# A change to a kernel

A Trainium2 kernel in raw Bass. Each change is traced through the code before it is run; then its result is given, and at the end why.

## The inputs

From the reference program:

~~~python
kernel_name = 'mk_gnn_preln_d1_gnn_r8_358d78'
_drawn_inputs = setup_inputs
def setup_inputs(seed: int=0):
    np.random.seed(seed)
    _w = jnp.asarray
    def _rec_inputs():
        import jax
        import jax.numpy as jnp
        _gk = jax.random.key(seed)
        x = -4.129e-05 + 1 * jax.random.normal(jax.random.fold_in(_gk, 1), (6250, 128), jnp.float32)
        src = jax.random.randint(jax.random.fold_in(_gk, 2), (200000,), 0, 6250, jnp.int32)
        dst = jax.random.randint(jax.random.fold_in(_gk, 3), (200000,), 0, 6250, jnp.int32)
        _o = jnp.argsort(dst, stable=True)
        src = src[_o]
        dst = dst[_o]
        edge_type_16 = jax.random.randint(jax.random.fold_in(_gk, 12), (200000,), 0, 16, jnp.int32)
        return (x, src, dst, edge_type_16)
    x, src, dst, edge_type_16 = _rec_inputs()
    def _L0_gnn_setup():
        import jax, jax.numpy as jnp
        import numpy as np
        N_NODES = 6250
        N_REL = 16
        EMB = 128
        N_BASES = 16
        N_EDGES = 125000
        key = jax.random.key(seed)
        ks = jax.random.split(key, 9)
        src = jax.random.randint(ks[0], (N_EDGES,), 0, N_NODES)
        rel = jax.random.randint(ks[1], (N_EDGES,), 0, N_REL)
        dst = jax.random.randint(ks[2], (N_EDGES,), 0, N_NODES)
        embeddings = jax.random.normal(ks[3], (N_NODES, EMB), dtype=jnp.float32)
        tokeys = jax.random.normal(ks[4], (EMB, EMB), dtype=jnp.float32) / np.sqrt(EMB)
        toqueries = jax.random.normal(ks[5], (EMB, EMB), dtype=jnp.float32) / np.sqrt(EMB)
        relations = jax.random.normal(ks[6], (N_REL, EMB), dtype=jnp.float32)
        comps = jax.random.normal(ks[7], (N_REL, N_BASES), dtype=jnp.float32) / np.sqrt(N_BASES)
        bases_w = jax.random.normal(ks[8], (N_BASES, EMB, EMB), dtype=jnp.float32) / np.sqrt(EMB)
        return {'src': src, 'rel': rel, 'dst': dst, 'embeddings': embeddings, 'tokeys': tokeys, 'toqueries': toqueries, 'relations': relations, 'comps': comps, 'bases_w': bases_w}
    _L0_gnn_all = _L0_gnn_setup()
    _L0_gnn_in = {k: v for k, v in _L0_gnn_all.items() if k in ('tokeys', 'toqueries', 'relations', 'comps', 'bases_w')}
    del _L0_gnn_all
    return {'x': x, 'src': src, 'dst': dst, 'edge_type_16': edge_type_16, 'L0_gnn_tokeys': _L0_gnn_in['tokeys'], 'L0_gnn_toqueries': _L0_gnn_in['toqueries'], 'L0_gnn_relations': _L0_gnn_in['relations'], 'L0_gnn_comps': _L0_gnn_in['comps'], 'L0_gnn_bases_w': _L0_gnn_in['bases_w']}
def setup_inputs(seed=0):
    import zlib
    import numpy as np
    out = dict(_drawn_inputs(seed))
    spreads = {}
    factors = {}
    for name, (base, spread) in spreads.items():
        noise = np.random.default_rng([zlib.crc32(name.encode()), seed]).standard_normal(out[name].shape)
        drawn = base * np.exp(spread * noise) if base else spread * noise
        out[name] = jnp.asarray(drawn.astype(out[name].dtype))
    for name, factor in factors.items():
        out[name] = (out[name] * factor).astype(out[name].dtype)
    return out
~~~

## The kernel

This version passes the check below. Parts that the changes do not touch are left out, as marked.

~~~python
from contextlib import ExitStack
import concourse.bass as bass
from concourse import mybir
from concourse.alu_op_type import AluOpType as ALU
ACT = mybir.ActivationFunctionType
AX = mybir.AxisListType
F32 = mybir.dt.float32
F16 = mybir.dt.float16
BF16 = mybir.dt.bfloat16
I32 = mybir.dt.int32
P = 128
EMB = 128
EPS = 1e-5
def program(nc, x, src, dst, rel, tokeys, toqueries, relations, comps, bases_w, out):
    N = x.shape[0]
    E = src.shape[0]
    R = relations.shape[0]
    NBASE = comps.shape[1]
    assert R == 16 and NBASE == 16 and x.shape[1] == EMB
    NB = -(-N // P)
    LASTN = N - (NB - 1) * P
    EP = 125
    NCOL = E // EP
    TC = 32
    NCH = NCOL // TC
    assert E == EP * NCOL and NCOL == NCH * TC
    WIN = 80
    G = 36
    BCAP = G * P
    STRIDE = 2 * BCAP
# ... lines 31 to 34 left out
    NS = 2 * NBP
# ... lines 36 to 38 left out
    TOP = (NS - 1) * STRIDE
    NREC = -(-(TOP + E + 2 * BCAP) // (8 * WIN)) * 8 * WIN
    assert NREC % P == 0 and TOP % P == 0
    HOLE = int(2 * BIG) + 1
    SENT = HOLE << 11
    ZROWS = max(N, HOLE + 1) * R + 2 * R
    EK = EP // 16 * 16
    Z = nc.dram_tensor("Z_messages", (ZROWS, EMB), F32, kind="Internal").ap()
    stream = nc.dram_tensor("bucket_streams", (NREC // P, P), F32, kind="Internal").ap()
    flat = stream.rearrange("(o a) p -> o (a p)", o=1)
    by_window = stream.rearrange("a p -> (a p)").rearrange("(a w) -> a w", w=WIN)
    with ExitStack() as ctx:
        def sb(name, shape, dt):
            return ctx.enter_context(nc.sbuf_tensor(name, shape, dt))
# ... lines 53 to 58 left out
        Gbuf = [arena[:, p * G * EMB:(p + 1) * G * EMB].rearrange("p (k i) -> p k i", k=G) for p in range(2)]
# ... lines 60 to 62 left out
        raw = [stage[0:EP, k * NCOL:(k + 1) * NCOL].bitcast(I32) for k in range(5)]
# ... lines 64 to 118 left out
        POSI = sb("POSI", [NS, 1], I32)
# ... lines 120 to 122 left out
        IDXW = [sb(f"IDXW{p}", [NS, 1], I32) for p in range(2)]
# ... lines 124 to 129 left out
        QI = sb("QI", [P, 2], I32)
# ... lines 131 to 139 left out
        zrow = sb("zrow", [2 * R, EMB], F32)
        NT = sb("NT", [NB, 17], F32)
        NTI = sb("NTI", [NB, 2], I32)
        ROWI = sb("ROWI", [1, 7 * NB + 1], I32)
        PM = sb("PM", [P, G], F32)
        LOHI = sb("LOHI", [P, 2 * NB], F32)
        NX = sb("NX", [NB, 2, P], F32)
        upto16 = sb("upto16", [NB, NB], F32)
        PARI = sb("PARI", [NB, 2], I32)
# ... lines 149 to 154 stand in the diff
        RRF = sb("RRF", [P, G], BF16)
        OHR = [sb(f"OHR{p}", [P, G, R], BF16) for p in range(2)]
        WC = sb("WC", [P, 6, P], F32)
        W3 = sb("W3", [P, 2, P], BF16)
        CX = sb("CX", [P, P], F32)
        VR = sb("VR", [P, 8, R], F32)
        ORD = sb("ORD", [P, G, 4, R], BF16)
        RS = sb("RS", [P, 8, R], F32)
# ... lines 163 to 165 left out
        O = [sb(f"O{p}", [P, EMB], F32) for p in range(2)]
        small = M2[0:EP, 0:4, :, :].rearrange("p k x r -> p (k x r)")
        gen_bucket, gen_bw = small[:, 0:NB], small[:, 64:64 + NB]
        gen_r, gen_we = small[:, 128:128 + R], small[:, 160:161]
        gen_node = PR[0][0:EP, :]
        gen_nodeT = HT[0][:, 0:EP]
        gen_rows = SO[0:EP, 0:EMB]
        gen_idx = RI[0:EP, 0:1]
# ... lines 174 to 180 stand in the diff
        s = {n: sem("s_" + n) for n in names}
        zst = [s["zst0"], s["zst1"]]
        rl = [s["rl0"], s["rl1"]]
        gat = [s["gat0"], s["gat1"]]
        land = [s[f"land{k}"] for k in range(4)]
        GROUP = 8
        PACED = FLOOR - 1
        FIRSTK = 1
        group_tiles = [range(max(FIRSTK, GROUP * q), min(GROUP * (q + 1), PACED)) for q in range(4)]
# ... lines 190 to 195 stand in the diff
            return ap.unsqueeze(1).broadcast_to([ap.shape[0], n, *ap.shape[1:]])
        def pairs(ap):
            return ap.rearrange("p (c two) -> p c two", two=2)
        def over_pairs(ap, n):
            return ap.unsqueeze(2).broadcast_to([ap.shape[0], ap.shape[1], n, 2])
        NCOUNT = bank[7][0:NS, 0:1]
        S8M = bank[0][0:EP, 0:NG * NS]
        BTM = bank[1][0:EP, 0:NG * NS]
# ... lines 204 to 209 left out
        def run_steps(eng, step, last):
            for i in range(4):
                step(i, i % 2)
            with eng.Fori(2, (NB - 1) // 2) as j:
# ... lines 214 to 217 left out
        def dyn(i):
            return not isinstance(i, int)
        block = ctx.enter_context(nc.Block())
        @block.sync
        def _(sp):
# ... lines 223 to 236 left out
            sp.dma_start(Z[(HOLE - 1) * R:(HOLE + 1) * R, :], zrow[:, :]).then_inc(s["zrow"], 16)
            sp.wait_ge(s["marks_sb"], 1)
            sp.dma_start(stream[STRIDE // P:(1 + NB) * STRIDE // P, :].rearrange("(b s) p -> b (s p)", s=STRIDE // P)[:, 0:G * P], marks).then_inc(s["marks_st"], 16)
            sp.dma_start(stream[(NS - NB) * STRIDE // P:(NS - 1) * STRIDE // P, :].rearrange("(b s) p -> b (s p)", s=STRIDE // P)[:, 0:G * P],
                         marks[0:NB - 1, :]).then_inc(s["marks_st"], 16)
            sp.dma_start(stream[TOP // P - 1:TOP // P, :], marks[0:1, 0:P]).then_inc(s["marks_st"], 16)
            def store_z(i, par, skip, n=P):
                zr = Z[bass.ds(i * (P * R) + skip * R, n * R), :].rearrange("(p r) i -> p (r i)", r=R)
# ... lines 245 to 248 left out
            with sp.Fori(0, LOW) as j:
                store_z(j * 2, 0, 0)
                store_z(j * 2 + 1, 1, 0)
            with sp.Fori(LOW, (NB - 1) // 2) as j:
# ... lines 253 to 255 left out
            sp.wait_ge(s["scat"], NCH * 16)
            sp.wait_ge(s["nt_row"], 1)
            bad = sp.value_load(ROWI[0:1, 3 * NB:3 * NB + 1], min_val=0, max_val=16 * NB)
            with sp.If(bad < 1):
                def join(b, half):
                    at = sp.value_load(ROWI[0:1, bass.ds(b + (3 + half) * NB + 1, 1)], min_val=0, max_val=TOP + E + P)
                    sp.dma_start(flat[:, bass.ds(at, BCAP)], flat[:, bass.ds((NS - 1 - half * NBP - b) * STRIDE, BCAP)])\
                        .then_inc(s["join"], 16)
# ... lines 264 to 270 stand in the diff
                        join(b + 1, 0)
                        sp.wait_ge(s["join"], b * 32 + 32)
                        sp.sem_inc(s["sp_go"], 1)
                        join(b + 1, 1)
                    if dyn(b) or b >= 2:
# ... lines 276 to 281 stand in the diff
                        sp.wait_ge(s["join"], 32)
# ... lines 283 to 293 stand in the diff
                sp.wait_ge(zst[0], 64 * ((NB + 1) // 2))
                sp.wait_ge(zst[1], 64 * (NB // 2))
                for k, a in enumerate((src, dst, rel)):
                    sp.dma_start(raw[k], ev(a)).then_inc(s["g_edges"], 16)
                sp.wait_ge(s["g_out"], 1)
                sp.dma_start(out[0:(NB - 1) * P, :].rearrange("(b p) i -> p b i", p=P), X[:, 0:NB - 1, :])\
                    .then_inc(s["g_stored"], 16)
                sp.dma_start(out[(NB - 1) * P:N, :], X[0:LASTN, NB - 1, :]).then_inc(s["g_stored"], 16)
                sp.wait_ge(s["g_stored"], 32)
        @block.gpsimd
        def _(pool):
# ... lines 305 to 321 left out
            g.iota(PARI[:, 0:1], [[0, 1]], base=0, channel_multiplier=1)
            g.memset(epsc[:], EPS)
            g.iota(POSI[:], [[0, 1]], base=TOP, channel_multiplier=-STRIDE)
# ... lines 325 to 345 left out
            for p in range(2):
                g.memset(Gbuf[p], 0.0).then_inc(s["marks_sb"], 1)
            def chunk_counts(i, par):
# ... lines 349 to 351 left out
                g.tensor_tensor(POS[:, bass.ds(i + 1, 1)], POS[:, bass.ds(i, 1)], COUNT[:, bass.ds(i, 1)], ALU.add)\
                    .then_inc(s["pos"], 1)
            def window_index(i, par):
                if dyn(i) or i >= 2:
                    pool.wait_ge(s["scat"], i * 16 - 16)
                g.tensor_copy(IDXW[par][:], POS[:, bass.ds(i, 1)]).then_inc(s["idxw"], 1)
            def scatter(i, par):
# ... lines 359 to 364 left out
                pool.sem_inc(s["pool_go"], 1)
                g.indirect_dma_start(by_window, bass.IndirectOffsetOnAxis(IDXW[par][:, 0:1], 1), REC[par][:], None)\
# ... lines 367 to 385 left out
            bad = pool.value_load(ROWI[0:1, 3 * NB:3 * NB + 1], min_val=0, max_val=16 * NB)
            with pool.If(bad < 1):
                def gather(b, par, turn):
                    last = not dyn(b) and b == NB - 1
                    n = pool.value_load(ROWI[0:1, bass.ds(b, 1)], min_val=FLOOR, max_val=G)
                    pool.wait_ge(s["idx"], b + 1)
                    if dyn(b) or b >= 2:
                        pool.wait_ge(s["acc"], b - 1)
                        pool.wait_ge(s["shared"], b - 1)
                    pool.sem_inc(s["pool_go"], 1)
                    def tile(k):
                        g.indirect_dma_start(Gbuf[par][:, k, :], None, Z, bass.IndirectOffsetOnAxis(IDX[turn][:, k:k + 1], 0))\
                            .then_inc(land[k // GROUP] if last and k < PACED else gat[par], 16)
                    def tail(k):
                        with pool.If(n > k):
                            tile(k)
# ... lines 402 to 408 stand in the diff
                gather(1, 1, 1)
                with pool.Fori(0, (NB - 3) // 4) as j:
                    for k in range(2, 6):
                        gather(j * 4 + k, k % 2, k % 4)
                for b in range(2 + (NB - 3) // 4 * 4, NB):
                    gather(b, b % 2, b % 4)
            with pool.If(bad > 0):
                with pool.Fori(0, NCOL) as t:
                    pool.wait_ge(s["g_idx"], t + 1)
                    pool.sem_inc(s["pool_go"], 1)
                    g.indirect_dma_start(gen_rows, None, Z, bass.IndirectOffsetOnAxis(gen_idx, 0))\
                        .then_inc(s["g_rows"], 16)
        @block.vector
        def _(dve):
            v = nc.vector
            cnt = {}
            def chain(ins, name):
                cnt[name] = cnt.get(name, 0) + 1
                ins.then_inc(s[name], 1)
                dve.wait_ge(s[name], cnt[name])
            dve.wait_ge(s["edges_in"], 96)
            SRC, DST, REL, A, B = raw
            v.tensor_scalar(A, SRC, 7, None, ALU.logical_shift_right).then_inc(s["edges_done"], 1)
            chain(v.tensor_scalar(B, SRC, P - 1, None, ALU.bitwise_and), "edge")
            chain(v.tensor_scalar(SRC, DST, 1, None, ALU.logical_shift_right), "edge")
# ... lines 434 to 446 left out
            def bucket_onehot(i, par):
# ... lines 448 to 451 left out
                v.tensor_tensor(OHB[par][:].rearrange("p t (c two) -> p t c two", two=2), over_b(pairs(iotaB[:]), TC),
                                over_pairs(q2[:, bass.ds(i * TC, TC), :], NBP // 2), ALU.is_equal).then_inc(s["ohb"], 1)
# ... lines 454 to 485 left out
            def payload(i, par, k):
# ... lines 487 to 489 left out
                v.tensor_tensor(PAY[par][:, :, k, :].rearrange("p t (c two) -> p t c two", two=2),
                                OHB[par][:].rearrange("p t (c two) -> p t c two", two=2),
                                over_pairs(half[:, bass.ds(i * TC, TC), :], NBP // 2), ALU.mult).then_inc(s["pay"], 1)
# ... lines 493 to 512 left out
            def ranks(i):
# ... lines 514 to 516 left out
                v.tensor_tensor(RK2[:], RK16[:].unsqueeze(2).broadcast_to([EP, TC, 2]), LOC[:, bass.ds(i * TC, TC)].unsqueeze(2).broadcast_to([EP, TC, 2]),
# ... lines 518 to 546 left out
            v.tensor_tensor(ENDS[:, 0:1], POS[:, NCH:NCH + 1], POS[:, 0:1], ALU.subtract).then_inc(s["ends"], 1)
# ... lines 548 to 550 left out
            chain(v.tensor_copy(NT[:, 0:1], bank[0][0:NB, 0:1]), "nt")
            chain(v.tensor_scalar(NT[:, 4:5], bank[0][0:NB, 1:2], 1.0, None, ALU.min), "nt")
            col = lambda k: NT[:, k:k + 1]
            chain(v.tensor_scalar(NTI[:, 0:1], col(0), float(P - 1), None, ALU.add), "nt")
            chain(v.tensor_scalar(NTI[:, 1:2], NTI[:, 0:1], 7, 7, ALU.logical_shift_right, ALU.logical_shift_left), "nt")
            chain(v.tensor_tensor(col(5), NTI[:, 1:2], col(0), ALU.subtract), "nt")
            chain(v.tensor_scalar(col(7), PARI[:, 0:1], 0.0, None, ALU.is_equal), "nt")
            chain(v.tensor_tensor(col(5), col(5), col(7), ALU.mult), "nt")
            chain(v.tensor_tensor(col(5), col(5), col(0), ALU.add), "nt")
            chain(v.tensor_scalar(col(7), col(5), 1.0 / 16.0, None, ALU.mult), "nt")
            dve.wait_ge(s["nt_total"], 1)
            chain(v.tensor_copy(col(8), bank[0][0:NB, 2:3]), "nt")
            chain(v.scalar_tensor_tensor(out=col(9), in0=col(7), scalar=-16.0, in1=col(8), op0=ALU.mult, op1=ALU.add), "nt")
            chain(v.tensor_scalar(NTI[:, 0:1], col(9), float(P - 1), None, ALU.add), "nt")
            chain(v.tensor_scalar(NTI[:, 1:2], NTI[:, 0:1], 7, None, ALU.logical_shift_right), "nt")
            chain(v.tensor_scalar(col(15), NTI[:, 1:2], float(TOP // P - 1), None, ALU.add), "nt")
            chain(v.tensor_scalar(col(10), NTI[:, 1:2], float(P), None, ALU.mult), "nt")
            chain(v.tensor_tensor(col(11), col(9), col(10), ALU.subtract), "nt")
            chain(v.tensor_tensor(col(12), col(11), col(0), ALU.add), "nt")
            chain(v.tensor_scalar(NTI[:, 0:1], col(12), float(P - 1), None, ALU.add), "nt")
            chain(v.tensor_scalar(NTI[:, 1:2], NTI[:, 0:1], 7, None, ALU.logical_shift_right), "nt")
            chain(v.tensor_copy(col(16), NTI[:, 1:2]), "nt")
            chain(v.tensor_scalar(col(1), col(16), 1.0, float(FLOOR), ALU.add, ALU.max), "nt")
# ... lines 574 to 579 stand in the diff
            chain(v.tensor_tensor(col(4), col(4), col(5), ALU.max), "nt")
            chain(v.tensor_scalar(col(5), ENDS[0:NB, 0:1], float(P), None, ALU.is_lt), "nt")
            chain(v.tensor_tensor(col(4), col(4), col(5), ALU.max), "nt")
            chain(v.tensor_scalar(col(13), col(9), float(TOP), None, ALU.add), "nt")
            chain(v.tensor_tensor(col(14), col(13), ENDS[0:NB, 0:1], ALU.add), "nt")
            chain(v.tensor_copy(NX[:, 0, :], col(11).broadcast_to([NB, P])), "nt")
            chain(v.tensor_copy(NX[:, 1, :], col(12).broadcast_to([NB, P])), "nt")
            dve.wait_ge(s["nt_mm"], 1)
            v.tensor_copy(LOHI[:], bank[7][:, 352:352 + 2 * NB]).then_inc(s["x3"], 1)
            v.tensor_copy(ROWI[:], bank[7][0:1, 0:7 * NB + 1]).then_inc(s["nt_row"], 1)
            dve.wait_ge(s["nt_row"], 1)
            bad = dve.value_load(ROWI[0:1, 3 * NB:3 * NB + 1], min_val=0, max_val=16 * NB)
            with dve.If(bad < 1):
                def records(b):
                    dve.wait_ge(s["rl_t"], b + 1)
                    if dyn(b) or b >= 1:
                        dve.wait_ge(s["dec"], b * 2)
                        dve.wait_ge(s["idx"], b)
                    v.tensor_copy(RI[:], bank[3][:, 0:G]).then_inc(s["ri"], 1)
                def tables(b, par):
                    dve.wait_ge(s["ri"], b + 1)
                    if dyn(b) or b >= 1:
                        dve.wait_ge(s["rrf"], b)
                    v.tensor_scalar(NLI[:, 0, :], RI[:], 127, None, ALU.bitwise_and).then_inc(s["dec"], 1)
                    v.tensor_scalar(NLI[:, 1, :], RI[:], 7, R - 1, ALU.logical_shift_right, ALU.bitwise_and)\
                        .then_inc(s["dec"], 1)
                    v.tensor_scalar(INV[:], PM[:], LOHI[:, bass.ds(b, 1)], None, ALU.is_lt).then_inc(s["inv"], 1)
                    dve.wait_ge(s["inv"], b * 2 + 1)
                    v.scalar_tensor_tensor(out=INV[:], in0=PM[:], scalar=LOHI[:, bass.ds(b + NB, 1)], in1=INV[:],
                                           op0=ALU.is_ge, op1=ALU.add).then_inc(s["inv"], 1)
                    dve.wait_ge(s["dec"], b * 2 + 2)
                    dve.wait_ge(s["inv"], b * 2 + 2)
                    if dyn(b) or b >= 1:
                        dve.wait_ge(s["ohn"], b)
                        dve.wait_ge(s["ohr"], b)
                    v.tensor_copy(NLF[:], NLI[:, 0, :]).then_inc(s["nlf"], 1)
                    v.scalar_tensor_tensor(out=RRF[:], in0=INV[:], scalar=float(R), in1=NLI[:, 1, :], op0=ALU.mult, op1=ALU.add)\
                        .then_inc(s["rrf"], 1)
                    dve.wait_ge(s["nlf"], b + 1)
                    dve.wait_ge(s["rrf"], b + 1)
                    if dyn(b) or b >= 2:
                        dve.wait_ge(s["ow"], b * 9 - 9)
                        dve.wait_ge(s["ord"], b - 1)
                    v.tensor_tensor(OHR[par][:], over_b(iotaP[:, 0:R], G), over_t(RRF[:], R), ALU.is_equal)\
# ... lines 624 to 633 stand in the diff
                    if dyn(b) or b >= 1:
                        dve.wait_ge(s["cx"], b)
                    for h in range(2):
                        v.tensor_tensor(own8[:, 4 * h:4 * h + 4, :], bank[h][:, :].rearrange("p (t n) -> p t n", t=4),
                                        over_t(T8[:, 4 * h:4 * h + 4], P), ALU.mult).then_inc(s["cm"], 1)
                    dve.wait_ge(s["cm"], b * 2 + 2)
                    if dyn(b) or b >= 1:
                        dve.wait_ge(s["cs"], b)
                    v.tensor_copy(VR[:], V[:, bass.ds(b, 1), :].broadcast_to([P, 8, R])).then_inc(s["vr"], 1)
                    v.tensor_reduce(CX[:], own8.rearrange("p t n -> p n t"), AX.X, ALU.add).then_inc(s["cx"], 1)
                def weights(b, par):
                    dve.wait_ge(s["cs"], b + 1)
# ... lines 646 to 654 left out
                    link(v.tensor_tensor(WC[:, 4, :], WC[:, 3, :], W3[:, 0, :], ALU.subtract), 6)
                    link(v.tensor_copy(W3[:, 1, :], WC[:, 4, :]), 7)
                    link(v.tensor_tensor(WC[:, 5, :], WC[:, 4, :], W3[:, 1, :], ALU.subtract), 8)
# ... lines 658 to 660 left out
                    if dyn(b) or b >= 1:
                        dve.wait_ge(s["lk"], b * 5)
                    for h in range(2):
                        half = slice(64 * h, 64 * h + 64)
                        v.scalar_tensor_tensor(out=BD[half, h, :], in0=W3[half, 0, :], scalar=X3[half, 0:1],
                                               in1=WC[half, 1, :], op0=ALU.mult, op1=ALU.add).then_inc(s["bd"], 1)
                def weighted_onehot(b, par):
                    if dyn(b) or b >= 1:
                        dve.wait_ge(s["acc"], b)
                    for k in range(5):
                        dve.wait_ge(s["lk"], b * 5 + k + 1)
                        for h in range(2 if k < 4 else 1):
                            n = 8 * k + 4 * h
                            v.tensor_tensor(OW[:, n:n + 4, :], OHN[par][:, n:n + 4, :],
                                            bank[LKB[k % 2][h]][:, :].rearrange("p (t n) -> p t n", t=4), ALU.mult)\
                                .then_inc(s["ow"], 1)
                def finish(b, par):
                    dve.wait_ge(s["acc"], b + 1)
                    if dyn(b) or b >= 2:
                        dve.wait_ge(ost[par], out_total(b))
# ... lines 681 to 691 stand in the diff
                    if dyn(b) or b + 1 < NB:
                        tables(b + 1, 1 - par)
                    if dyn(b) or 1 <= b:
                        finish(b - 1, 1 - par)
                    if dyn(b) or b < NB:
                        weighted_onehot(b, par)
                stored = {}
                out_total = lambda b: stored["o"]
                for p in range(2):
                    dve.wait_ge(zst[p], 64 * ((NB + 1 - p) // 2))
                v.tensor_copy(iotaP, iotaN[:]).then_inc(s["iota_p"], 1)
                v.memset(BD[:], 0.0).then_inc(s["iota_p"], 1)
                identt = identf[:].rearrange("p (t r) -> p t r", r=R)
                v.tensor_reduce(CX[:, 0:R], identt.rearrange("p t r -> p r t"), AX.X, ALU.add).then_inc(s["masks"], 1)
                v.tensor_reduce(T8[:], identt, AX.X, ALU.add).then_inc(s["masks"], 1)
                dve.wait_ge(s["masks"], 2)
                v.tensor_copy(RS[:], over_b(CX[:, 0:R], 8)).then_inc(s["iota_p"], 1)
                v.tensor_tensor(X3[:], T8[:, 0:3], T8[:, 4:7], ALU.add).then_inc(s["iota_p"], 1)
# ... lines 710 to 724 stand in the diff
                chain(v.tensor_scalar(raw[3], raw[0], P - 1, None, ALU.bitwise_and), "g_prep")
                chain(v.tensor_copy(gen_nloc, raw[3]), "g_prep")
                chain(v.tensor_scalar(raw[3], raw[1], 12, 1, ALU.logical_shift_right, ALU.logical_shift_left), "g_prep")
                chain(v.tensor_tensor(raw[4], raw[1], raw[3], ALU.add), "g_prep")
                chain(v.tensor_scalar(raw[4], raw[4], 4, None, ALU.logical_shift_left), "g_prep")
                chain(v.tensor_tensor(raw[3], raw[4], raw[2], ALU.bitwise_or), "g_prep")
                chain(v.tensor_copy(gen_rel, raw[2]), "g_prep")
                chain(v.memset(gen_cnt, 0.0), "g_prep")
                chain(v.memset(gen_acc, 0.0), "g_prep")
                dve.sem_inc(s["g_counted"], 2)
                dve.sem_inc(s["g_added"], 2)
                def masks(t, base):
                    v.tensor_scalar(gen_node, iotaN[0:EP, :], gen_nloc[:, bass.ds(t, 1)], None, ALU.is_equal)\
                        .then_inc(s["g_mask"], 1)
                    v.tensor_tensor(gen_bucket, iotaB[:, 0:NB], q2[:, bass.ds(t, 1), 0].broadcast_to([EP, NB]), ALU.is_equal)\
                        .then_inc(s["g_mask"], 1)
                    v.tensor_scalar(gen_r, iotaN[0:EP, 0:R], gen_rel[:, bass.ds(t, 1)], None, ALU.is_equal)\
# ... lines 742 to 745 left out
                with dve.Fori(0, NCOL) as t:
                    masks(t, t * 4)
# ... lines 748 to 757 left out
                with dve.Fori(0, NCOL) as t:
                    v.tensor_copy(gen_idx, raw[3][:, bass.ds(t, 1)]).then_inc(s["g_idx"], 1)
                    masks(t, t * 4 + 4 * NCOL)
# ... lines 761 to 781 left out
        def _(act):
# ... lines 783 to 806 left out
            def normalise(i):
                if dyn(i) or i >= 1:
                    act.wait_ge(s["th"], i)
                a.activation(H[:], X[:, bass.ds(i, 1), :].rearrange("p a i -> p (a i)"), ACT.Identity,
                             bias=shift[:, bass.ds(i, 1)], scale=rstd[:, bass.ds(i, 1)]).then_inc(s["h"], 1)
# ... lines 812 to 821 left out
            def copy_prefix(i, par):
# ... lines 823 to 827 left out
                a.copy(COUNT[:, bass.ds(i, 1)], NCOUNT).then_inc(s["ncount"], 1)
# ... lines 829 to 839 left out
            def copy_rec(i, par):
# ... lines 841 to 844 left out
                if dyn(i) or i < NB:
                    a.activation(V[:, bass.ds(i, 1), :].rearrange("p a r -> p (a r)"), bank[3][:, 256:256 + R],
# ... lines 847 to 883 left out
            with act.Fori(2, (NB - 1) // 2) as j:
# ... lines 885 to 889 left out
            bad = act.value_load(ROWI[0:1, 3 * NB:3 * NB + 1], min_val=0, max_val=16 * NB)
            with act.If(bad < 1):
                def spread_relations(b, par):
                    act.wait_ge(s["ohr"], b + 1)
                    if dyn(b) or b >= 1:
                        act.wait_ge(s["tp"], b)
                    a.copy(ORD[:], OHR[par][:].unsqueeze(2).broadcast_to([P, G, 4, R])).then_inc(s["ord"], 1)
                def store_out(b, par, n=P):
# ... lines 898 to 914 stand in the diff
                    for k in range(3):
                        n = min(8, G // 2 - 8 * k)
                        a.copy(ORT[:, 8 * k:8 * k + n, :].rearrange("p k e -> p (k e)"),
                               bank[TPB[k]][:, :].bitcast(BF16)[:, 0:n * P]).then_inc(s["oht"], 1)
# ... lines 919 to 934 stand in the diff
                with act.Fori(0, NCOL) as t:
                    act.wait_ge(s["g_turn_mm"], t + 1)
                    a.copy(gen_nodeT, bank[6][:, 0:EP]).then_inc(s["g_turned"], 1)
        @block.tensor
        def _(pe):
            t_ = nc.tensor
            pe.wait_ge(s["const"], 4)
            pe.wait_ge(s["w_in"], 64)
# ... lines 943 to 1031 left out
                if dyn(i) or 2 <= i:
                    records(i - 2, par)
            sums(0, 0)
            prefix(0)
            run_steps(pe, step, NCH)
            pe.wait_ge(s["s8_sb"], NCH)
            pe.wait_ge(s["ends"], 2)
            t_.matmul(bank[0][0:NB, 0:2], both[:], ENDS[:], start=True, stop=True).then_inc(s["ends_mm"], 1)
            step(NCH + 1, (NCH + 1) % 2)
# ... lines 1041 to 1047 stand in the diff
            t_.matmul(bank[7][0:1, 3 * NB:3 * NB + 1], NT[:, 4:5], upto16[:, NB - 1:NB], start=True, stop=True)
            for k in range(4):
                t_.transpose(bank[7][0:1, (3 + k) * NB + 1:(4 + k) * NB + 1], NT[:, 13 + k:14 + k], identf[0:NB, 0:NB])
            for k in range(2):
                mm = t_.matmul(bank[7][:, 352 + k * NB:352 + (k + 1) * NB], NX[:, k, :], identf[0:NB, 0:NB], start=True, stop=True)
            mm.then_inc(s["nt_mm"], 1)
            pe.wait_ge(s["nt_row"], 1)
            pe.wait_ge(s["rec_sb"], NCH)
            pe.wait_ge(s["v"], NCH)
            bad = pe.value_load(ROWI[0:1, 3 * NB:3 * NB + 1], min_val=0, max_val=16 * NB)
            with pe.If(bad < 1):
                def turn_records(b, par, rl_total):
                    pe.wait_ge(rl[par], rl_total)
                    if dyn(b) or b >= 1:
                        pe.wait_ge(s["ri"], b)
                    if dyn(b) or b >= 2:
                        pe.wait_ge(s["w"], b * 10 - 10)
                    pe.sem_inc(s["pe_go"], 1)
                    t_.transpose(bank[3][:, 0:G], RL[par][:], identf[0:G, 0:G]).then_inc(s["rl_t"], 1)
                def tables(b, par):
                    pe.wait_ge(s["ohn"], b + 1)
                    pe.wait_ge(s["ohr"], b + 1)
                    if dyn(b) or b >= 1:
                        pe.wait_ge(s["ow"], b * 9)
# ... lines 1072 to 1077 left out
                    mm.then_inc(s["cnt"], 1)
                    if dyn(b) or b >= 1:
                        pe.wait_ge(s["oht"], b * 3)
                    pe.wait_ge(s["ord"], b + 1)
# ... lines 1082 to 1084 left out
                    mm.then_inc(s["tp"], 1)
                def sum_counts(b):
                    pe.wait_ge(s["v"], NCH)
                    pe.wait_ge(s["cx"], b + 1)
                    if dyn(b) or b + 1 < NB:
                        pe.wait_ge(s["ri"], b + 2)
                    pe.wait_ge(s["vr"], b + 1)
                    t_.matmul(VT, VR[:].rearrange("p t r -> p (t r)"), identf[:], start=True, stop=True)
                    t_.matmul(CNT, RS[:].rearrange("p t r -> p (t r)"), CX[:], start=True, stop=True).then_inc(s["cs"], 1)
                def lookups(b):
                    pe.wait_ge(s["oht"], b * 3 + 3)
                    pe.wait_ge(s["bd"], b * 2 + 2)
                    for k in range(5):
                        if k >= 2:
                            pe.wait_ge(s["ow"], b * 9 + 2 * k - 2)
                        for m in range(4 if k < 4 else 2):
                            mm = t_.matmul(bank[LKB[k % 2][m // 2]][:, m % 2 * 2 * P:(m % 2 + 1) * 2 * P], ORT[:, 4 * k + m, :],
# ... lines 1102 to 1108 stand in the diff
                        pe.wait_ge(s["o"], b)
                    def add(k, start=False, stop=False):
                        return t_.matmul(bank[2][:, 0:EMB], OW[:, k, :], Gbuf[par][:, k, :], start=start, stop=stop)
                    if not dyn(b) and b == NB - 1:
                        for q in range(4):
                            pe.wait_ge(land[q], 16 * len(group_tiles[q]))
                            for k in group_tiles[q]:
                                add(k, start=(k == FIRSTK))
                        rest = range(PACED, G)
                    else:
# ... lines 1119 to 1147 stand in the diff
                    pe.wait_ge(s["g_mask"], t * 4 + 4)
                    pe.wait_ge(s["g_counted"], t * 2 + 2)
                    for k in range(2):
                        mm = t_.matmul(bank[k][:, 0:HALF], gen_node, gen_br_flat[:, k * HALF:(k + 1) * HALF],
                                       start=True, stop=True)
                    mm.then_inc(s["g_cnt_mm"], 1)
                pe.wait_ge(s["g_counted"], NCOL * 2 + 2)
                with pe.Fori(0, NCOL) as t:
                    pe.wait_ge(s["g_mask"], t * 4 + 4 * NCOL + 4)
# ... lines 1157 to 1185 left out
~~~

## The check

Each version is built for the chip and then run in the instruction-level simulator with its race detector on. The run must end, and the outputs must be finite and agree with the reference within bounds. A version can fail by a data race, a semaphore race, a deadlock, NaN or inf, wrong values, a read of memory that it has not written, or a refusal by the build. The simulator fills memory that was never written with NaN and refuses most reads of bytes that still belong to an earlier tile.

## Change 1, to the kernel above

~~~diff
--- before.py
+++ after.py
@@ -149,6 +149,8 @@
         RL = [sb(f"RL{p}", [G, P], F32) for p in range(2)]
         RI = sb("RI", [P, G], I32)
         IDX = [sb(f"IDX{p}", [P, G], I32) for p in range(4)]
+        ONER = [sb(f"ONER{p}", [1, P], F32) for p in range(2)]
+        ONEZ = [sb(f"ONEZ{p}", [1, 2, P], I32) for p in range(2)]
         NLI = sb("NLI", [P, 2, G], I32)
         NLF = sb("NLF", [P, G], BF16)
         INV = sb("INV", [P, G], F32)
@@ -174,7 +176,7 @@
         names = """const x_in0 x_in1 x_in2 x_in3 x_in4 w_in bases_in edges_in kq_t kq_sb wt_mm wt_sb comps_d edge edges_done
             dup dense loc stat varr stdd ln ohb s8 s8_sb bt bt_sb ncount own fold half m_sum rk ohs idxw mx pos pay d_mm d_sb rec_mm rec_sb scat
             h th ht so_mm so_sb prod z_mm z_sb zst0 zst1 zrow v ends ends_mm nt nt_total nt_mm nt_row shared act_go join sp_go marks_sb marks_st
-            rl0 rl1 rl_t ri dec nlf idx inv rrf ohn ohr ord vr cnt cm cx cs masks x3 w w3 bd tp oht lk ow gat0 gat1 land0 land1 land2 land3 acc o ost0 ost1
+            rl0 rl1 rl_t ri dec nlf idx inv rrf ohn ohr ord vr cnt cm cx cs masks x3 w w3 bd tp oht lk ow gat0 gat1 land0 land1 land2 land3 oner0 oner1 onez row acc o ost0 ost1
             pool_go pe_go iota_p
             g_edges g_prep g_mask g_cnt_mm g_counted g_idx g_rows g_turn_mm g_turned g_lk g_own g_msg
             g_sum_mm g_added g_out g_stored""".split()
@@ -190,6 +192,10 @@
         ost = [s["ost0"], s["ost1"]]
         x_in = [s[f"x_in{k}"] for k in range(5)]
         XB = [(NB - 1) * k // 4 for k in range(5)]
+        oner = [s["oner0"], s["oner1"]]
+        ROWK = 1
+        ACTROWS = 32
+        ROWS = 16 * P
         def over_t(ap, n):
             return ap.unsqueeze(2).broadcast_to([ap.shape[0], ap.shape[1], n])
         def over_b(ap, n):
@@ -264,7 +270,26 @@
                 def load_records(b, par):
                     row = sp.value_load(ROWI[0:1, bass.ds(b + 5 * NB + 1, 1)], min_val=0, max_val=(TOP + E) // P)
                     sp.dma_start(RL[par][:, :], stream[bass.ds(row, G), :]).then_inc(rl[par], 16)
-                def bucket(b, par):
+                def load_one(b, turn, m):
+                    if dyn(b) or m >= 2:
+                        sp.wait_ge(s["onez"], m * 2 - 2)
+                        sp.sem_inc(s["sp_go"], 1)
+                    row = sp.value_load(ROWI[0:1, bass.ds(b + 5 * NB + 1, 1)], min_val=0, max_val=(TOP + E) // P)
+                    sp.dma_start(ONER[turn][:], stream[bass.ds(row + ROWK, 1), :]).then_inc(oner[turn], 16)
+                def single_rows(b, turn, m):
+                    sp.wait_ge(s["onez"], m * 2 + 2)
+                    sp.sem_inc(s["sp_go"], 1)
+                    if dyn(b) or b >= 3:
+                        sp.wait_ge(s["acc"], b - 1)
+                        sp.wait_ge(s["shared"], b - 1)
+                    sp.sem_inc(s["sp_go"], 1)
+                    for p in range(ACTROWS, P, 8):
+                        _, rows = nc.values_load_multi_w_load_instructions(
+                            ONEZ[turn][:, 1, p:p + 8], engines=[mybir.EngineType.SP], min_val=0, max_val=ZROWS - 1,
+                            skip_runtime_bounds_check_because="a record holds a row of Z or the empty row")
+                        for k in range(8):
+                            sp.dma_start(Gbuf[1][p + k:p + k + 1, ROWK, :], Z[bass.ds(rows[k], 1), :]).then_inc(s["row"], 16)
+                def bucket(b, par, turn=None, m=None):
                     sp.wait_ge(s["join"], b * 32 + 16)
                     sp.sem_inc(s["sp_go"], 1)
                     if dyn(b) or 1 <= b < NB - 1:
@@ -276,6 +301,10 @@
                         sp.wait_ge(s["rl_t"], b - 1)
                         sp.sem_inc(s["sp_go"], 1)
                     load_records(b, par)
+                    if par == 1:
+                        load_one(b, turn, m)
+                    if par == 1 and (dyn(b) or b >= 3):
+                        single_rows(b - 2, 1 - turn, m - 1)
                     if not dyn(b) and b == 0:
                         sp.wait_ge(rl[0], 16)
                         join(1, 0)
@@ -283,11 +312,15 @@
                         join(1, 1)
                 join(0, 1)
                 bucket(0, 0)
-                bucket(1, 1)
-                with sp.Fori(0, (NB - 1) // 2 - 1) as j:
-                    bucket(j * 2 + 2, 0)
-                    bucket(j * 2 + 3, 1)
-                bucket(NB - 1, 0)
+                bucket(1, 1, 0, 0)
+                with sp.Fori(0, (NB - 3) // 4) as j:
+                    bucket(j * 4 + 2, 0)
+                    bucket(j * 4 + 3, 1, 1, j * 2 + 1)
+                    bucket(j * 4 + 4, 0)
+                    bucket(j * 4 + 5, 1, 0, j * 2 + 2)
+                for b in range(2 + (NB - 3) // 4 * 4, NB):
+                    bucket(b, b % 2, b // 2 % 2, b // 2)
+                single_rows(NB - 2, (NB - 2) // 2 % 2, (NB - 2) // 2)
                 sp.wait_ge(ost[0], 16 * ((NB + 1) // 2))
                 sp.wait_ge(ost[1], 16 * (NB // 2))
             with sp.If(bad > 0):
@@ -402,7 +435,8 @@
                             if k + 1 < G:
                                 tail(k + 1)
                     for k in range(FIRSTK, FLOOR):
-                        tile(k)
+                        if par == 0 or k != ROWK:
+                            tile(k)
                     tail(FLOOR)
                 pool.wait_ge(s["marks_sb"], 3)
                 gather(0, 0, 0)
@@ -574,6 +608,7 @@
             chain(v.tensor_scalar(PARI[:, 1:2], PARI[:, 0:1], 1, None, ALU.bitwise_and), "nt")
             chain(v.tensor_scalar(col(6), PARI[:, 0:1], float(NB - 1), float(1 - PACED), ALU.is_equal, ALU.mult), "nt")
             chain(v.scalar_tensor_tensor(out=col(6), in0=col(1), scalar=-1.0, in1=col(6), op0=ALU.add, op1=ALU.add), "nt")
+            chain(v.tensor_tensor(col(6), col(6), PARI[:, 1:2], ALU.subtract), "nt")
             chain(v.tensor_tensor(col(3), col(6), PARI[:, 1:2], ALU.mult), "nt")
             chain(v.tensor_tensor(col(2), col(6), col(3), ALU.subtract), "nt")
             chain(v.tensor_scalar(col(5), col(0), float(MOST), None, ALU.is_gt), "nt")
@@ -624,10 +659,16 @@
                         .then_inc(s["ohr"], 1)
                     v.tensor_tensor(OHN[par], over_b(iotaP, G), over_t(NLF[:], P), ALU.is_equal)\
                         .then_inc(s["ohn"], 1)
-                def gather_index(b, turn):
+                def gather_index(b, turn, m, one_total):
                     dve.wait_ge(s["ri"], b + 1)
                     if dyn(b) or b >= 4:
                         dve.wait_ge(s["acc"], b - 3)
+                    if turn % 2 == 1:
+                        dve.wait_ge(oner[turn // 2], one_total)
+                        v.tensor_copy(ONEZ[turn // 2][:, 0, :], ONER[turn // 2][:]).then_inc(s["onez"], 1)
+                        dve.wait_ge(s["onez"], m * 2 + 1)
+                        v.tensor_scalar(ONEZ[turn // 2][:, 1, :], ONEZ[turn // 2][:, 0, :], 7, None, ALU.logical_shift_right)\
+                            .then_inc(s["onez"], 1)
                     v.tensor_scalar(IDX[turn][:], RI[:], 7, None, ALU.logical_shift_right).then_inc(s["idx"], 1)
                 def own_counts(b):
                     dve.wait_ge(s["cnt"], b + 1)
@@ -681,11 +722,11 @@
                     v.scalar_tensor_tensor(out=O[par][:], in0=bank[2][:, 0:EMB], scalar=0.0,
                                            in1=X[:, bass.ds(b, 1), :].rearrange("p a i -> p (a i)"), op0=ALU.max, op1=ALU.add)\
                         .then_inc(s["o"], 1)
-                def stepb(b, par, o_total, turn):
+                def stepb(b, par, o_total, turn, m, one_total):
                     stored["o"] = o_total
                     if dyn(b) or b + 1 < NB:
                         records(b + 1)
-                        gather_index(b + 1, turn)
+                        gather_index(b + 1, turn, m, one_total)
                     if dyn(b) or b < NB:
                         own_counts(b)
                         weights(b, par)
@@ -710,15 +751,15 @@
                 dve.wait_ge(s["iota_p"], 4)
                 dve.wait_ge(s["x3"], 1)
                 records(0)
-                gather_index(0, 0)
+                gather_index(0, 0, None, None)
                 tables(0, 0)
                 for b in range(2):
-                    stepb(b, b, 0, b + 1)
+                    stepb(b, b, 0, b + 1, b // 2, 16)
                 with dve.Fori(0, (NB - 3) // 4) as j:
                     for k in range(2, 6):
-                        stepb(j * 4 + k, k % 2, j * 32 + (k // 2 - 1 + k % 2) * 16, (k + 1) % 4)
+                        stepb(j * 4 + k, k % 2, j * 32 + (k // 2 - 1 + k % 2) * 16, (k + 1) % 4, j * 2 + k // 2, j * 16 + k // 4 * 16 + 16)
                 for b in range(2 + (NB - 3) // 4 * 4, NB + 1):
-                    stepb(b, b % 2, (b // 2 - 1 + b % 2) * 16, (b + 1) % 4)
+                    stepb(b, b % 2, (b // 2 - 1 + b % 2) * 16, (b + 1) % 4, b // 2, b // 4 * 16 + 16)
             with dve.If(bad > 0):
                 dve.wait_ge(s["marks_st"], 48)
                 dve.wait_ge(s["g_edges"], 48)
@@ -898,17 +939,32 @@
                     act.wait_ge(s["o"], b + 1)
                     act.sem_inc(s["act_go"], 1)
                     a.dma_start(out[bass.ds(b * P, n), :], O[par][0:n, :]).then_inc(ost[par], 16)
-                def shared_tile(b, par):
+                def single_rows(b, turn, m):
+                    act.wait_ge(s["onez"], m * 2 + 2)
+                    act.sem_inc(s["act_go"], 1)
+                    if dyn(b) or b >= 3:
+                        act.wait_ge(s["acc"], b - 1)
+                        act.wait_ge(s["shared"], b - 1)
+                    act.sem_inc(s["act_go"], 1)
+                    for p in range(0, ACTROWS, 8):
+                        _, rows = nc.values_load_multi_w_load_instructions(
+                            ONEZ[turn][:, 1, p:p + 8], engines=[mybir.EngineType.Activation], min_val=0, max_val=ZROWS - 1,
+                            skip_runtime_bounds_check_because="a record holds a row of Z or the empty row")
+                        for k in range(8):
+                            a.dma_start(Gbuf[1][p + k:p + k + 1, ROWK, :], Z[bass.ds(rows[k], 1), :]).then_inc(s["row"], 16)
+                def shared_tile(b, par, row_total):
                     last = act.value_load(ROWI[0:1, bass.ds(b + 6 * NB + 1, 1)], min_val=0, max_val=G - 1)
                     g_total = act.value_load(ROWI[0:1, bass.ds(b + (1 + par) * NB, 1)], min_val=16 * (FLOOR - PACED), max_val=16 * G * (NB + 1) // 2)
                     act.wait_ge(gat[par], g_total)
                     act.sem_inc(s["act_go"], 1)
+                    if par == 1:
+                        act.wait_ge(s["row"], row_total)
                     if dyn(b) or b >= 1:
                         act.wait_ge(s["acc"], b)
                         act.wait_ge(s["shared"], b)
                     a.copy(Gbuf[1 - par][:, 0, :], Gbuf[par][:, bass.ds(last, 1), :].rearrange("p a i -> p (a i)"))\
                         .then_inc(s["shared"], 1)
-                def bucket(b, par):
+                def bucket(b, par, turn, m):
                     act.wait_ge(s["tp"], b + 1)
                     if dyn(b) or b >= 1:
                         act.wait_ge(s["lk"], b * 5)
@@ -919,16 +975,19 @@
                     if dyn(b) or b + 1 < NB:
                         spread_relations(b + 1, 1 - par)
                     if dyn(b) or b >= 1:
-                        shared_tile(b - 1, 1 - par)
+                        shared_tile(b - 1, 1 - par, m * ROWS)
                     if dyn(b) or b >= 2:
                         store_out(b - 2, par)
+                    if par == 1:
+                        single_rows(b, turn, m)
                 spread_relations(0, 0)
-                bucket(0, 0)
-                bucket(1, 1)
-                with act.Fori(1, (NB - 1) // 2) as j:
-                    bucket(j * 2, 0)
-                    bucket(j * 2 + 1, 1)
-                bucket(NB - 1, 0)
+                bucket(0, 0, 0, 0)
+                bucket(1, 1, 0, 0)
+                with act.Fori(0, (NB - 3) // 4) as j:
+                    for k in range(2, 6):
+                        bucket(j * 4 + k, k % 2, k // 2 % 2, j * 2 + k // 2)
+                for b in range(2 + (NB - 3) // 4 * 4, NB):
+                    bucket(b, b % 2, b // 2 % 2, b // 2)
                 store_out(NB - 2, 1)
                 store_out(NB - 1, 0, LASTN)
             with act.If(bad > 0):
@@ -1041,7 +1100,7 @@
             pe.wait_ge(s["ncount"], NCH)
             pe.wait_ge(s["nt"], 9)
             t_.matmul(bank[0][0:NB, 2:3], upto16[:], NT[:, 7:8], start=True, stop=True).then_inc(s["nt_total"], 1)
-            pe.wait_ge(s["nt"], 34)
+            pe.wait_ge(s["nt"], 35)
             t_.matmul(bank[7][0:1, 0:NB], NT[:, 1:2], identf[0:NB, 0:NB], start=True, stop=True)
             for p in range(2):
                 t_.matmul(bank[7][0:1, (1 + p) * NB:(2 + p) * NB], NT[:, 2 + p:3 + p], upto16[:], start=True, stop=True)
@@ -1102,7 +1161,7 @@
                                            BD[:].rearrange("p t n -> p (t n)"), start=(m % 2 == 0), stop=True,
                                            skip_group_check=True)
                         mm.then_inc(s["lk"], 1)
-                def aggregate(b, par):
+                def aggregate(b, par, row_total):
                     g_total = pe.value_load(ROWI[0:1, bass.ds(b + (1 + par) * NB, 1)], min_val=16 * (FLOOR - PACED), max_val=16 * G * (NB + 1) // 2)
                     pe.wait_ge(s["ow"], b * 9 + 9)
                     if dyn(b) or b >= 1:
@@ -1119,29 +1178,31 @@
                         rest = range(FIRSTK, G)
                     pe.wait_ge(gat[par], g_total)
                     pe.sem_inc(s["pe_go"], 1)
+                    if par == 1:
+                        pe.wait_ge(s["row"], row_total)
                     if dyn(b) or b >= 1:
                         pe.wait_ge(s["shared"], b)
                     add(0, start=(rest[0] == FIRSTK))
                     for k in rest:
                         mm = add(k, stop=(k == G - 1))
                     mm.then_inc(s["acc"], 1)
-                def stepb(b, par, rl_total):
+                def stepb(b, par, rl_total, row_total=None):
                     if dyn(b) or b + 1 < NB:
                         turn_records(b + 1, 1 - par, rl_total)
                     if dyn(b) or b < NB:
                         tables(b, par)
                         sum_counts(b)
                     if dyn(b) or b >= 1:
-                        aggregate(b - 1, 1 - par)
+                        aggregate(b - 1, 1 - par, row_total)
                     if dyn(b) or b < NB:
                         lookups(b)
                 turn_records(0, 0, 16)
                 stepb(0, 0, 16)
                 stepb(1, 1, 32)
                 with pe.Fori(1, (NB - 1) // 2) as j:
-                    stepb(j * 2, 0, j * 16 + 16)
+                    stepb(j * 2, 0, j * 16 + 16, j * ROWS)
                     stepb(j * 2 + 1, 1, j * 16 + 32)
-                stepb(NB - 1, 0, 0)
+                stepb(NB - 1, 0, 0, (NB - 1) // 2 * ROWS)
                 stepb(NB, 1, 0)
             with pe.If(bad > 0):
                 with pe.Fori(0, NCOL) as t:
~~~

### Trace

1. The hunks, in order.
   - Buffers ONER (2 × [1,128] F32) and ONEZ (2 × [1,2,128] I32).
   - Semaphores oner0, oner1, onez and row, with constants ROWK=1, ACTROWS=32, ROWS=2048.
   - SP: `load_one` fetches one record row, `single_rows` copies rows p=32..127 of tile 1 into `Gbuf[1]`; the loop becomes period four.
   - Pool: odd buckets skip tile 1.
   - DVE `nt` chain: parity subtracted from col(6).
   - DVE `gather_index`: fills ONEZ for odd buckets; new arguments through `stepb`.
   - ACT: `single_rows` for p=0..31, a `row` wait in `shared_tile`, period-four loop.
   - PE: `nt` wait 34 becomes 35; `row` wait in `aggregate`.

2. Sizes. N=6250 gives NB=49, so (NB-3)//4=11. The period-four dynamic loops cover b=2..45 and the static tails 46, 47, 48, on DVE 49 too. The last bucket, 48, is even, so its paced `land` path never skips tile 1. NCOL=1600, NCH=50.

3. `nt` count. Up to `col(7)*1/16` there are 9 chained ops, matching `wait_ge(s["nt"], 9)`. Then col(8) is 10, col(1) is 21, PARI 22, col(6) 23 and 24, the new op 25, col(3) 26, col(2) 27, the three ops on col(5)/col(4) reach 29, then 30, 31, col(13) 32, col(14) 33, and NX 34 and 35. The wait of 35 is exact. PARI[:,1] is chained before its use.

4. Gather totals. An odd bucket has n tiles; tile 0 is shared and tile 1 is copied, leaving n-2 Pool gathers. col(6) = n-1-1 agrees. Even buckets keep n-1. col(3) takes the odd rows only, col(2) the rest. The last bucket is n-1+(1-PACED), unchanged by parity 0.

5. Does ONEZ hold the same indices as column 1 of IDX? `RL` is `stream[row:row+G]`, transposed, so RI[p,1] is stream[row+1, p]. ONER is `stream[bass.ds(row + ROWK, 1), :]`; copy to I32, shift by 7. Identical. The source row lies well below NREC/128 because NREC leaves 2*BCAP spare.

6. Can a later join be writing that stream row? `join(b+1,0)` is awaited before the load. `join(b+1,1)` begins about half a bucket after bucket b+1 starts, roughly 6000 records past bucket b's start. Row 1 is untouched.

7. Turn and m arithmetic. SP: b=1 (turn 0, m 0), b=3 (1,1), b=5 (0,2), b=47 (23%2=1, 23). DVE stepb(b even) calls gather_index(b+1): b=0 turn 1, so buffer 0, m=0, one_total 16; b=2 turn 3, buffer 1, m=1, total 16; b=4 (k=4, j=0) turn 1, buffer 0, m=2, total 0+16+16=32; b=46 turn 3, m=23, total 11*16+16=192, and buffer 1 has had 12 loads. All agree. ACT: k//2%2 gives b=3 turn 1 and m=1, b=5 turn 0 and m=2. SP's delayed call `single_rows(b - 2, 1 - turn, m - 1)` gives b=1 at bucket 3 with turn 0, m=0, and 45 at bucket 47 with turn 0, m=22; the final call is 47 with turn 1, m=23.

8. ONER reuse: load m waits `onez` ≥ 2m-2, meaning odd bucket m-2 has done both its DVE ops. Only one load per `oner` semaphore is in flight, so the total cannot be met by mixed increments. The copy-to-shift hazard is closed by `dve.wait_ge(s["onez"], m * 2 + 1)`.

9. ONEZ reuse: DVE overwrites at bucket b+4. SP finished reading for b in its bucket(b+2), before load_one(b+4). ACT's reads precede its row DMAs, which precede acc of b; `gather_index` waits acc ≥ (b+4)-3 = b+1. Both readers are closed.

10. Row totals. Each odd bucket adds (96+32)*16=2048. PE stepb(2j) aggregates bucket 2j-1 with j*2048: j=1 gives 2048, j=23 gives 47104, and the last is 24*2048=49152. ACT shared_tile(b-1) uses m=b//2: b=2 gives 2048, b=48 gives 49152. Can rows of the next odd bucket satisfy the wait early? Both issuers wait acc ≥ b-1 and shared ≥ b-1, so PE and ACT have already passed the earlier `row` wait. The Trainium skill does not say how large a semaphore value may be; 49152 exceeds the other totals.

11. Overwriting `Gbuf[1][:,1,:]`: acc ≥ b-1 means bucket b-2 was accumulated, and shared ≥ b-1 that its last tile was copied. For b=1 there is no such wait. Is the initial `g.memset(Gbuf[p], 0.0)` ordered before SP's writes? Pool waits `marks_sb` 3, SP only 1. SP has, however, waited `scat` NCH*16, and those scatters wait on `idxw`, raised by Pool copies issued after the memsets. The skill's GPSIMD page says consecutive Pool instructions are no barrier between Q7 cores, so a `tensor_copy` on NS partitions proves little for core 7's partitions.

12. Correction to the doubt in step 11: completion of an instruction needs all eight cores' signals, and each core is FIFO, idle cores still answering, so a later Pool instruction's increment follows the memset on every core. ACT is further ordered: shared_tile(0) waits `gat[0]`, which follows Pool's `marks_sb` wait.

13. Z reads. DVE waits all of zst[0] and zst[1] before records(0), so `onez` carries the Z stores to SP and ACT. The empty rows depend on `zrow`, but tile 1 of a roughly 4081-record bucket holds only real records; the shared edge is in tile 0.

14. Deadlock? PE aggregate(1) in stepb(2) needs SP bucket(3): rl_t ≥ 2 (from stepb(0)), load_records(3), load_one(3), single_rows(1) with onez 2 from DVE stepb(0). PE turn_records(3) precedes aggregate(1) and its load precedes single_rows. Middle, b-1 odd: SP bucket(b+1) needs rl_t ≥ b, acc and shared ≥ b-2, all from stepb(b-2) or earlier. ACT single_rows(b) needs acc b-1 from PE stepb(b-1), while tp for b+1 comes later. At the end, bucket 47's SP rows follow bucket(48)'s load, and stepb(48) turns no new record. No cycle.

15. Legality. DMA of one partition, 512 bytes, DRAM to SBUF on SP and ACT is allowed. Shift on I32 SBUF is as elsewhere. Growth is 3 KiB per partition; the SBUF total cannot be formed from the printed lines. Register use of `values_load_multi_w_load_instructions`, eight per group, depends on the builder and is not shown. About four semaphores are added.

16. Weighing. No ordering, count or index fault was found. The riskiest access is the SP/ACT row write into `Gbuf[1]`, closed by `wait_ge(s["acc"], b - 1)` and `wait_ge(s["shared"], b - 1)`, with `wait_ge(s["row"], row_total)` for its readers. What remains is refusal for space or registers, or a limit on the 49152 count. A pass is expected.

Verdict before the run: it passes the check (chance of passing: 71 in 100).

### Result

The version passed the check.

## Why change 1 passed

A near version failed with a semaphore race:

~~~text
SemaphoreRace: SP (I-582) increments semaphore 200:s_oner from 16 to 32 and is not ordered after DVE (I-5773)'s wait for it >= 16, which can be met by SP (I-373) (incremented it to 16) and also by this update: on hardware the wait may pass after either.
~~~

From that version to this one (the hunks that bear on the fault; 2 others are left out):

~~~diff
--- before.py
+++ after.py
@@ -193,4 +193,5 @@
         x_in = [s[f"x_in{k}"] for k in range(5)]
         XB = [(NB - 1) * k // 4 for k in range(5)]
+        oner = [s["oner0"], s["oner1"]]
         ROWK = 1
         ACTROWS = 32
@@ -275,5 +276,5 @@
                         sp.sem_inc(s["sp_go"], 1)
                     row = sp.value_load(ROWI[0:1, bass.ds(b + 5 * NB + 1, 1)], min_val=0, max_val=(TOP + E) // P)
-                    sp.dma_start(ONER[turn][:], stream[bass.ds(row + ROWK, 1), :]).then_inc(s["oner"], 16)
+                    sp.dma_start(ONER[turn][:], stream[bass.ds(row + ROWK, 1), :]).then_inc(oner[turn], 16)
                 def single_rows(b, turn, m):
                     sp.wait_ge(s["onez"], m * 2 + 2)
@@ -659,10 +660,10 @@
                     v.tensor_tensor(OHN[par], over_b(iotaP, G), over_t(NLF[:], P), ALU.is_equal)\
                         .then_inc(s["ohn"], 1)
-                def gather_index(b, turn, m):
+                def gather_index(b, turn, m, one_total):
                     dve.wait_ge(s["ri"], b + 1)
                     if dyn(b) or b >= 4:
                         dve.wait_ge(s["acc"], b - 3)
                     if turn % 2 == 1:
-                        dve.wait_ge(s["oner"], m * 16 + 16)
+                        dve.wait_ge(oner[turn // 2], one_total)
                         v.tensor_copy(ONEZ[turn // 2][:, 0, :], ONER[turn // 2][:]).then_inc(s["onez"], 1)
                         dve.wait_ge(s["onez"], m * 2 + 1)
@@ -751,13 +752,13 @@
                 dve.wait_ge(s["x3"], 1)
                 records(0)
-                gather_index(0, 0, None)
+                gather_index(0, 0, None, None)
                 tables(0, 0)
                 for b in range(2):
-                    stepb(b, b, 0, b + 1, b // 2)
+                    stepb(b, b, 0, b + 1, b // 2, 16)
                 with dve.Fori(0, (NB - 3) // 4) as j:
                     for k in range(2, 6):
-                        stepb(j * 4 + k, k % 2, j * 32 + (k // 2 - 1 + k % 2) * 16, (k + 1) % 4, j * 2 + k // 2)
+                        stepb(j * 4 + k, k % 2, j * 32 + (k // 2 - 1 + k % 2) * 16, (k + 1) % 4, j * 2 + k // 2, j * 16 + k // 4 * 16 + 16)
                 for b in range(2 + (NB - 3) // 4 * 4, NB + 1):
-                    stepb(b, b % 2, (b // 2 - 1 + b % 2) * 16, (b + 1) % 4, b // 2)
+                    stepb(b, b % 2, (b // 2 - 1 + b % 2) * 16, (b + 1) % 4, b // 2, b // 4 * 16 + 16)
             with dve.If(bad > 0):
                 dve.wait_ge(s["marks_st"], 48)
~~~

The riskiest spot is the pair of single-row loads in flight. `load_one` waits only if `dyn(b) or m >= 2`, for `onez` ≥ 2m-2; for load 1, in the first trip of SP's loop, that is `onez` ≥ 0, which is met at once and orders nothing. The `rl_t` wait before it is met without DVE having reached its wait for load 0. In the near version both increment `s["oner"]`. DVE's wait for m=0 is ≥ 16, and nothing orders SP's second increment (16 to 32) after that wait or after the first increment. This is what the message states for I-582, I-5773 and I-373.

The passing version uses `.then_inc(oner[turn], 16)` and `dve.wait_ge(oner[turn // 2], one_total)`. Load m shares its semaphore only with m-2, m-4 and so on. `sp.wait_ge(s["onez"], m * 2 - 2)` holds it until both DVE ops of m-2 are done, so DVE's wait for m-2 has already passed. The totals follow: 16 for buckets 1 and 3, 32 for bucket 5, 192 for bucket 47, the twelfth load of buffer 1.

The deciding rule is behind the message: an increment that could meet a `>=` wait in place of those that the wait counted must be ordered after that wait or after the increments that the wait counted. One semaphore per in-flight slot meets it here. No chip run was made.

The trace in hindsight. The forecast was right. Step 8 decided it: "Only one load per `oner` semaphore is in flight", tied to `onez` ≥ 2m-2. Step 7 recounts correctly: 16, 16, 32 and 192.

Step 3 is false in "the three ops on col(5)/col(4) reach 29": two ops follow 27, the `is_gt` and the `max`, giving 28 and 29; the final 35 is right.

Step 12 rested partly on left-out lines for the order of SP after the memset. Step 15's doubts about space and registers are settled by the build, and step 10's about 49152 only for the simulator; on a chip that total is not run.

To carry over. When a change adds double-buffered DMA loads that share one counting semaphore, check whether the second load can be issued before the first has completed and before the consumer's wait on the first has passed. If it can, give each buffer its own semaphore and recount the totals per buffer.
